# A change to a kernel

A Trainium2 kernel in raw Bass. Each change is traced through the code before it is run; then its result is given, and at the end why.

## The inputs

The reference program's inputs, by name, type and shape:

~~~text
x: float32 [32, 128, 128]
ctx_512: float32 [32, 128, 64]
L0_attn_W_qkv: float32 [128, 384]
L0_attn_W_out: float32 [128, 128]
L0_xattn_ln1_g: float32 [128]
L0_xattn_ln1_b: float32 [128]
L0_xattn_ln2_g: float32 [128]
L0_xattn_ln2_b: float32 [128]
L0_xattn_a1_wq: float32 [16, 128, 32]
L0_xattn_a1_wk: float32 [16, 128, 32]
L0_xattn_a1_wv: float32 [16, 128, 32]
L0_xattn_a1_li1_w: float32 [512, 128]
L0_xattn_a1_li1_b: float32 [128]
L0_xattn_a1_lnx_g: float32 [128]
L0_xattn_a1_lnx_b: float32 [128]
L0_xattn_a1_lny_g: float32 [128]
L0_xattn_a1_lny_b: float32 [128]
L0_xattn_a1_ln3_g: float32 [128]
L0_xattn_a1_ln3_b: float32 [128]
L0_xattn_a1_li2_w: float32 [128, 512]
L0_xattn_a1_li2_b: float32 [512]
L0_xattn_a1_li3_w: float32 [512, 128]
L0_xattn_a1_li3_b: float32 [128]
L0_xattn_a2_wq: float32 [16, 128, 32]
L0_xattn_a2_wk: float32 [16, 64, 32]
L0_xattn_a2_wv: float32 [16, 64, 32]
L0_xattn_a2_li1_w: float32 [512, 128]
L0_xattn_a2_li1_b: float32 [128]
L0_xattn_a2_lnx_g: float32 [128]
L0_xattn_a2_lnx_b: float32 [128]
L0_xattn_a2_lny_g: float32 [64]
L0_xattn_a2_lny_b: float32 [64]
L0_xattn_a2_ln3_g: float32 [128]
L0_xattn_a2_ln3_b: float32 [128]
L0_xattn_a2_li2_w: float32 [128, 512]
L0_xattn_a2_li2_b: float32 [512]
L0_xattn_a2_li3_w: float32 [512, 128]
L0_xattn_a2_li3_b: float32 [128]
L0_ffn_gate_w: float32 [8, 128]
L0_ffn_experts_gate_up: float32 [8, 352, 128]
L0_ffn_experts_down: float32 [8, 128, 176]
L0_ffn_shared_gate_w: float32 [352, 128]
L0_ffn_shared_up_w: float32 [352, 128]
L0_ffn_shared_down_w: float32 [128, 352]
L0_ffn_shared_expert_gate_w: float32 [1, 128]
L1_attn_w_attn: float32 [384, 128]
L1_attn_b_attn: float32 [384]
L1_attn_w_proj: float32 [128, 128]
L1_attn_b_proj: float32 [128]
L1_attn_w_fc: float32 [512, 128]
L1_attn_b_fc: float32 [512]
L1_attn_w_mlp_proj: float32 [128, 512]
L1_attn_b_mlp_proj: float32 [128]
L1_xattn_Wq: float32 [128, 1024]
L1_xattn_Wk: float32 [64, 1024]
L1_xattn_Wv: float32 [64, 1024]
L1_xattn_Wo: float32 [1024, 128]
L1_xattn_bo: float32 [128]
L1_ffn_gate_w: float32 [8, 128]
L1_ffn_rms_w: float32 [128]
L1_ffn_W1: float32 [8, 352, 128]
L1_ffn_W2: float32 [8, 352, 128]
L1_ffn_W3: float32 [8, 128, 352]
L2_attn_Wq: float32 [256, 128]
L2_attn_Wk: float32 [256, 128]
L2_attn_Wv: float32 [1024, 128]
L2_attn_Wo: float32 [128, 1024]
L2_xattn_Wq: float32 [128, 128]
L2_xattn_bq: float32 [128]
L2_xattn_Wk: float32 [64, 128]
L2_xattn_bk: float32 [128]
L2_xattn_Wv: float32 [64, 128]
L2_xattn_bv: float32 [128]
L2_ffn_w1: float32 [8, 512, 128]
L2_ffn_w2: float32 [8, 128, 256]
L2_ffn_router_w: float32 [8, 128]
L3_attn_Wq: float32 [128, 128]
L3_attn_bq: float32 [128]
L3_attn_Wk: float32 [128, 128]
L3_attn_bk: float32 [128]
L3_attn_Wv: float32 [128, 128]
L3_attn_bv: float32 [128]
L3_xattn_Wq: float32 [128, 128]
L3_xattn_bq: float32 [128]
L3_xattn_Wk: float32 [64, 128]
L3_xattn_bk: float32 [128]
L3_xattn_Wv: float32 [64, 128]
L3_xattn_bv: float32 [128]
L3_ffn_router_w: float32 [8, 128]
L3_ffn_w1: float32 [8, 256, 128]
L3_ffn_w2: float32 [8, 128, 256]
~~~

## The kernel

This version passes the check below. Parts that the changes do not touch are left out, as marked.

~~~python
import itertools
import math
from contextlib import ExitStack
import numpy as np
import concourse.bass as bass
from concourse import mybir
F32 = mybir.dt.float32
BF16 = mybir.dt.bfloat16
U32 = mybir.dt.uint32
I32 = mybir.dt.int32
ALU = mybir.AluOpType
ACT = mybir.ActivationFunctionType
AX_X = mybir.AxisListType.X
P = 128
CTX = 64
HEADS = 16
BANK = 512
# ... lines 18 to 20 left out
EXPERTS = 8
# ... lines 22 to 27 left out
ROWS = 2 * HALF_ROWS
# ... lines 29 to 33 left out
def lines(name, **k):
# ... lines 35 to 45 left out
def heads(name, dense=False, **k):
# ... lines 47 to 80 left out
def experts(name, chunks, **k):
# ... lines 82 to 101 left out
def sparse(name, size, np, pace, **k):
# ... lines 103 to 117 left out
    return dict(kind="single", name=name, group=4, ctx="plain", adds=("x",), store="x",
                norm_eps=None, affine=False, out_bias=False,
                weights=[("wq", P, P), ("wk", CTX, P), ("wv", CTX, P), ("bq", P, 1), ("bk", P, 1),
                         ("bv", P, P)])
def cosine(name):
    return dict(kind="cosine", name=name, group=4, ctx=None, adds=("x",), store="x",
                norm_eps=None, affine=False, out_bias=False,
                weights=[("wq", P, P), ("wkv", P, 2 * P), ("bq", P, 1), ("bkv", P, 2 * P)])
PARTS = [
# ... lines 127 to 142 left out
    sparse("L2_ffn", 128, 2, 1.5),
    cosine("L3_attn"),
    single("L3_cross"),
    sparse("L3_ffn", 128, 2, 1.2, func=ACT.Gelu, gated=False, routing="top"),
]
for p, follower in zip(PARTS, PARTS[1:]):
# ... lines 149 to 155 stand in the diff
CONSTS_BF = [("ident", P), ("causal", P), ("window", P), ("before", P), ("ones", P)]
def columns(fields):
    at, place = 0, {}
    for f in fields:
        place[f[0]] = (at, f[-2] if len(f) == 3 else P, f[-1])
        at += f[-1]
# ... lines 162 to 177 left out
def signal_counts(p):
    n = dict(z_ready=1, zt_ps=1, zt_ready=1, tail_read=1, tail_step=tail_steps(p), tail_done=1)
    if p["store"] != "xo":
        n.update(tail_var=1, tail_rstd=1)
        if p["name"] == "L0_attn":
            n.update(tail_var=2, tail_rstd=2)
    if p["norm_eps"] or p.get("rms_eps"):
        n.update(front_stats=1, front_aggr=1, front_var=1, front_rstd=1)
        if p.get("rms_eps"):
            n.update(front_sq=2)
# ... lines 188 to 201 stand in the diff
        n.update(proj_ps=per, proj_ev=per, s_ps=2, s_max=2, mx_ps=2, mx_ev=2, st_ps=2, p_exp=4, pv_ps=2,
                 p_rec=2 if p["dense"] else 4, o_norm=2, o_ps=1, cleared=1 / 16)
        if p["mask"]:
            n.update(p_mask=4)
        if p["mask"] == "window":
            n.update(p_cut=4)
# ... lines 208 to 211 left out
    elif p["kind"] == "narrow":
        n.update(qk_ps=2, qk_ev=2, kb_ready=4, s_ps=8, s_max=8, n_max=8, p_exp=8, p_rec=2, t_ps=8,
                 t_ev=8, pv_ps=2, o_norm=2, ot_ps=2, o_ev=2, v_ps=2, v_ev=2, o_ps=2)
    elif p["kind"] == "sparse":
        each, once = TILES // STEPS, 1 / STEPS
        n.update(gate_ps=1, logits=1, top=1, top_at=1, index=1, hot=1, chosen=1, counted=1, run=1,
                 rank_ps=1, ranked=1, picked=1, place=1, slot=1, scattered0=64, scattered1=64, count_ps=2 * once,
                 table=2 * TABLE * once, moved=10 * once, shifted=once, w_exp=once, w_den=once, w_rec=once, w_ready=once,
                 xt_ps=each, xt_ev=each, up_ps=each, act_ev=each, t_ps=each, t_ev=each, y_ps=each, y_ev=each,
                 comb=1 + p["shared"] + p["twice"])
# ... lines 222 to 233 left out
        n.update(up_ps=4, act_ev=4, y_ps=1)
    elif p["kind"] == "single":
        n.update(q_ps=1, k_ps=1, q_ev=1, k_ev=1, v_ps=1, v_ev=1, s_ps=1, s_max=1, s_read=1,
                 p_exp=1, p_sum=1, p_rec=1, t_ps=1, t_ev=1, pv_ps=1, ctx_in0=8, ctx_in1=8)
# ... lines 238 to 240 left out
        n.update(kv_ps=2, kv_ev=2, kcs=1, q_ps=1, q_ev=1, qcs=1, o_ps=1, kvb_ps=1, kvb_ev=1)
    return n
class After:
    def __init__(self, base, per_step):
        self.base, self.n = base, per_step
    def __call__(self, i, k):
        return self.base + k if isinstance(i, int) and i == 0 else i * self.n + (self.base + k)
def bcast(ap, axis, count):
    ap = ap.unsqueeze(axis)
    shape = list(ap.shape)
    shape[axis] = count
    return ap.to_broadcast(shape)
def run_tailed(eng, steps, front, body, following, tail, unrolled=False):
# ... lines 254 to 269 left out
def build_program(nc, x, ctx, ctx_t, consts, consts_bf, weights, out, parts, batch):
    with ExitStack() as stack:
        def sb(name, shape, dt=F32):
            return stack.enter_context(nc.sbuf_tensor(name, shape, dt))
        state = {n: sb(f"{n}_state", [P, batch, P]) for n in ("x", "a", "xo")}
# ... lines 275 to 280 left out
        def const(name):
            at, _, n = const_place[name]
            return const_sb[:, at:at + n]
        def const_bf(name):
            at, _, n = const_bf_place[name]
            return const_bf_sb[:, at:at + n]
        ident = const("ident")
# ... lines 288 to 307 left out
        ARENA = 18 * 1024 + 256
        arena = sb("arena", [P, ARENA])
# ... lines 310 to 313 left out
        psum_all = stack.enter_context(nc.psum_tensor("banks", [P, 8 * BANK], F32))
        psum = [psum_all[:, b * BANK:(b + 1) * BANK] for b in range(8)]
# ... lines 316 to 318 left out
        sem = {n: stack.enter_context(nc.semaphore(n)) for n in names}
# ... lines 320 to 326 left out
        afters = []
# ... lines 328 to 331 left out
        def weight(l, name):
            at, rows, n = columns(parts[l]["weights"])[0][name]
            return blocks[l % 2][0:rows, at:at + n]
# ... lines 335 to 355 left out
                eng.wait_ge(sem["tail_read"], afters[l - 1]["tail_read"](batch // parts[l - 1]["group"], 0))
        def rows_done(eng, l, upto):
            if l:
                g, n = parts[l - 1]["group"], (upto + parts[l - 1]["group"] - 1) // parts[l - 1]["group"]
                if parts[l - 1].get("late") and n > GROUPS:
                    eng.wait_ge(sem["late_done"], afters[l - 1]["late_done"](n - GROUPS, 0))
                else:
                    eng.wait_ge(sem["tail_done"], afters[l - 1]["tail_done"](n, 0))
# ... lines 364 to 367 left out
        def dve_early_front(eng, l):
            if early_front(l):
                rows_done(eng, l, parts[l]["group"])
                dve_front_stats(eng, l, 0)
                dve_front_norm(eng, l, 0)
        def pool_early_front(eng, l):
            if early_front(l):
                pool_front_rstd(eng, l, 0)
# ... lines 376 to 381 left out
                def cut(n):
                    at[0] += n
                    assert at[0] <= ARENA, (p["name"], at[0])
                    return arena[:, at[0] - n:at[0]]
# ... lines 386 to 496 left out
                eng.wait_ge(sem["zt_ready"], after["zt_ready"](0, j))
                for t in range(4):
                    ins = eng.transpose(psum[4][:, t * P:(t + 1) * P], rows[:, 4 * j + t, :], ident)
                ins.then_inc(sem["zt_ps"], 1)
            def gate(j):
                eng.wait_ge(sem["zt_ready"], after["zt_ready"](0, j + 1))
# ... lines 503 to 525 left out
                eng.wait_ge(sem["zt_ready"], after["zt_ready"](0, j + 1))
# ... lines 527 to 565 left out
                eng.wait_ge(sem["t_ev"], after["t_ev"](0, k))
                if k == 0:
                    eng.wait_ge(sem["zt_ready"], after["zt_ready"](0, STEPS))
# ... lines 569 to 571 left out
                ins.then_inc(sem["t_ps"], 1)
            def down(k, at):
                eng.wait_ge(sem["t_ev"], after["t_ev"](0, k + 1))
# ... lines 575 to 626 left out
                eng.wait_ge(sem["zt_ps"], after["zt_ps"](0, j + 1))
                if p["rms_eps"]:
                    eng.activation(b.zt[j % rings][:, :], psum[4][:, :], ACT.Identity, scale=weight(l, "gx"))\
                       .then_inc(sem["zt_ready"], 1)
                else:
                    eng.activation(b.zt[j % rings][:, :], psum[4][:, :], ACT.Copy).then_inc(sem["zt_ready"], 1)
# ... lines 633 to 658 left out
                        eng.wait_ge(sem["t_ps"], after["t_ps"](0, k - 1))
# ... lines 660 to 662 left out
                eng.wait_ge(sem["t_ps"], after["t_ps"](0, k + 1))
# ... lines 664 to 666 left out
                   .then_inc(sem["t_ev"], 1)
# ... lines 668 to 738 left out
        def pool_gather(eng, l, i, ts=range(4)):
# ... lines 740 to 744 left out
                    eng.wait_ge(sem["tail_read"], after["tail_read"](i - 2, 1))
# ... lines 746 to 790 left out
        def pool_late_rows(eng, l, n):
            i = GROUPS + n // 2
            if late_before(l) and i < STEPS:
                pool_gather(eng, l - 1, i, range(2 * (n % 2), 2 * (n % 2) + 2))
            if late_before(l) and n >= 3 and n % 2 and GROUPS <= i - 1 < STEPS:
                pool_late_rstd(eng, l - 1, i - 1)
        def dve_late_rows(eng, l, n):
            if late_before(l) and n >= 3 and n % 2 and (n - 3) // 2 < GROUPS:
                dve_late_sum(eng, l - 1, GROUPS + (n - 3) // 2)
            if late_before(l) and n >= 4 and n % 2 == 0 and (n - 4) // 2 < GROUPS:
                dve_late_norm(eng, l - 1, GROUPS + (n - 4) // 2)
# ... lines 802 to 949 left out
                    eng.wait_ge(sem["t_ps"], after["t_ps"](0, k - 1))
# ... lines 951 to 1058 left out
                def cut(n):
                    at[0] += n
                    assert at[0] <= ARENA
                    return arena[:, at[0] - n:at[0]]
# ... lines 1063 to 1087 left out
            def projected(count):
                eng.wait_ge(sem["proj_ev"], after["proj_ev"](0, count))
# ... lines 1090 to 1104 left out
                ins.then_inc(sem["zt_ps"], 1)
# ... lines 1106 to 1111 left out
                    eng.wait_ge(sem["zt_ready"], after["zt_ready"](0, j + 1))
# ... lines 1113 to 1117 left out
                    eng.wait_ge(sem["zt_ready"], after["zt_ready"](0, j + 2))
# ... lines 1119 to 1133 left out
                ins.then_inc(sem["proj_ps"], 1)
# ... lines 1135 to 1147 left out
                eng.wait_ge(sem["p_exp"], after["p_exp"](0, 2 * n))
# ... lines 1149 to 1157 left out
                ins.then_inc(sem["s_ps"], 1)
            def transposed_max(n):
                eng.wait_ge(sem["s_max"], after["s_max"](0, n + 1))
                eng.transpose(psum[7][:, 2 * P:3 * P], b.max[:, n % 2, :], ident).then_inc(sem["mx_ps"], 1)
            def scores_t(n):
                eng.wait_ge(sem["s_max"], after["s_max"](0, n + 1))
# ... lines 1164 to 1179 left out
                eng.wait_ge(sem["o_norm"], after["o_norm"](0, n))
# ... lines 1181 to 1184 left out
                second(n).then_inc(sem["pv_ps"], 1)
# ... lines 1186 to 1211 left out
            def output(i):
                chunks = 1 if p["dense"] else 4
                eng.wait_ge(sem["o_norm"], after["o_norm"](0, 2 * i + 2))
                for e in range(2):
                    for c in range(chunks):
                        ins = eng.matmul(psum[7][:, e * P:(e + 1) * P], b.o_t[:, i % 2, e, c, :],
                                         weight(l, "wo")[:, c * P:(c + 1) * P], start=(c == 0), stop=(c == chunks - 1))
                ins.then_inc(sem["o_ps"], 1)
# ... lines 1220 to 1227 left out
                eng.wait_ge(sem["zt_ready"], after["zt_ready"](0, j + 1))
# ... lines 1229 to 1241 left out
                        eng.wait_ge(sem["tail_read"], after["tail_read"](0, i - 1))
# ... lines 1243 to 1255 left out
                        eng.wait_ge(sem["zt_ready"], after["zt_ready"](0, i + 3))
# ... lines 1257 to 1266 left out
            eng.wait_ge(sem["tail_read"], after["tail_read"](0, groups - 1))
# ... lines 1268 to 1274 left out
                eng.wait_ge(sem["proj_ps"], after["proj_ps"](0, m + 1))
# ... lines 1276 to 1299 left out
                ins.then_inc(sem["proj_ev"], 1)
# ... lines 1301 to 1309 left out
                eng.wait_ge(sem["zt_ps"], after["zt_ps"](0, j + 1))
# ... lines 1311 to 1314 left out
                ins.then_inc(sem["zt_ready"], 1)
# ... lines 1316 to 1319 left out
            eng.wait_ge(sem["cleared"], after["cleared"](0, 1))
# ... lines 1321 to 1332 left out
                    eng.wait_ge(sem["pv_ps"], after["pv_ps"](0, n - 1))
# ... lines 1334 to 1336 left out
                       .then_inc(sem["p_exp"], 1)
# ... lines 1338 to 1353 left out
                eng.wait_ge(sem["s_ps"], after["s_ps"](0, n + 1))
# ... lines 1355 to 1357 left out
                                  b.s[:, :, :, :], AX_X, ALU.max).then_inc(sem["s_max"], 1)
            def reciprocals(n, half):
                if half == 0:
                    eng.wait_ge(sem["pv_ps"], after["pv_ps"](0, n + 1))
# ... lines 1362 to 1366 left out
                ins.then_inc(sem["p_rec"], 1)
            def normalise(n):
                i, e = n // 2, n % 2
                cols = P if p["dense"] else BANK
                eng.wait_ge(sem["p_rec"], after["p_rec"](0, (n + 1) * (1 if p["dense"] else 2)))
                eng.tensor_tensor(b.o_t[:, i % 2, e, :, :],
                                  psum[4][:, 0:cols].rearrange("p (c t) -> p c t", t=P),
                                  b.rec[:, 0:cols].rearrange("p (c t) -> p c t", t=P), ALU.mult)\
                   .then_inc(sem["o_norm"], 1)
# ... lines 1376 to 1380 left out
                eng.wait_ge(sem["o_ps"], after["o_ps"](0, i + 1))
# ... lines 1382 to 1387 left out
            eng.memset(b.max[:, :, :], 0.0).then_inc(sem["cleared"], 1)
# ... lines 1389 to 1392 left out
            eng.wait_ge(sem["cleared"], after["cleared"](0, 1))
# ... lines 1394 to 1443 left out
                eng.wait_ge(sem["p_exp"], after["p_exp"](0, k + 1))
# ... lines 1445 to 1447 left out
                        eng.wait_ge(sem["pv_ps"], after["pv_ps"](0, n - 1))
# ... lines 1449 to 1484 left out
                def cut(n):
                    at[0] += n
                    assert at[0] <= ARENA, (p["name"], at[0])
                    return arena[:, at[0] - n:at[0]]
# ... lines 1489 to 1505 left out
        def lines_z(j):
            return z_t[:, j % 2 * 2 * P:(j % 2 + 1) * 2 * P]
# ... lines 1508 to 1521 left out
            def shared_bank():
                eng.wait_ge(sem["zt_ready"], after["zt_ready"](0, used["zt"]))
                eng.wait_ge(sem["proj_ev"], after["proj_ev"](0, used["items"]))
                eng.wait_ge(sem["tail_read"], after["tail_read"](0, used["outs"]))
            def transposed_x(j):
                shared_bank()
                rows_done(eng, l, 2 * j + 2)
                for t in range(2):
                    ins = eng.transpose(psum[7][:, t * P:(t + 1) * P], state["x"][:, 2 * j + t, :], ident)
                ins.then_inc(sem["zt_ps"], 1)
                used["zt"] += 1
# ... lines 1533 to 1566 left out
            def transposes(n, g):
                t = 4 * n + g
                eng.wait_ge(sem["p_norm"], after["p_norm"](0, 2 * n + g // 2 + 1))
                eng.wait_ge(sem["t_ev"], after["t_ev"](0, max(t - 1, 0)))
                for h in range(4):
                    ins = eng.transpose(psum[4 + g % 2][:, h * P:(h + 1) * P], b.probs[:, n % 3, 4 * g + h, :],
                                        ident)
                ins.then_inc(sem["t_ps"], 1)
# ... lines 1575 to 1658 left out
        def act_lines(eng, l):
# ... lines 1660 to 1662 left out
            def transposed_x(j):
                eng.wait_ge(sem["zt_ps"], after["zt_ps"](0, j + 1))
                eng.activation(lines_z(j), psum[7][:, 0:2 * P], ACT.Copy).then_inc(sem["zt_ready"], 1)
            def projected(what, j, c):
# ... lines 1667 to 1674 left out
                elif p["taylor"]:
                    for s in range(2):
                        ins = eng.activation(b.q[:, s, :, :, :], both, ACT.Identity,
                                             scale=const("halves")[:, s:s + 1])
# ... lines 1679 to 1681 left out
            def exps(n, half):
                hs = slice(8 * half, 8 * half + 8)
                dst = b.probs[:, n % 3, hs, :]
# ... lines 1685 to 1692 left out
            def transposed(n, g):
                eng.wait_ge(sem["t_ps"], after["t_ps"](0, 4 * n + g + 1))
                eng.activation(b.probs_t[:, 4 * g:4 * g + 4, :],
                               psum[4 + g % 2][:, :].rearrange("p (h t) -> p h t", h=4), ACT.Copy)\
                   .then_inc(sem["t_ev"], 1)
# ... lines 1698 to 1712 left out
            for n in range(batch + 1):
                i, e = n // 2, n % 2
                items = line_items(p, i, e) if n < batch else []
                row, more = 0 < n <= batch, n + 1 < batch
# ... lines 1717 to 1745 left out
        def dve_lines(eng, l):
            p, after, b = parts[l], afters[l], LineBuffers(parts[l])
            groups = batch // 2
            def shift(n, half):
                k, hs = 2 * n + half, slice(8 * half, 8 * half + 8)
                eng.wait_ge(sem["s_ps"], after["s_ps"](0, n + 1))
                eng.tensor_reduce(b.max[:, hs], b.s[:, hs, :], AX_X, ALU.max).then_inc(sem["s_max"], 1)
                eng.wait_ge(sem["s_max"], after["s_max"](0, k + 1))
                if n >= 3 and half == 0:
                    eng.wait_ge(sem["t_ps"], after["t_ps"](0, 4 * (n - 2)))
                eng.tensor_tensor(b.probs[:, n % 3, hs, :], b.s[:, hs, :], bcast(b.max[:, hs], 2, P),
                                  ALU.subtract).then_inc(sem["s_read"], 1)
            def masked(n, half):
                eng.wait_ge(sem["s_read"], after["s_read"](0, 2 * n + half + 1))
                dst = b.probs[:, n % 3, 8 * half:8 * half + 8, :]
                eng.scalar_tensor_tensor(out=dst, in0=dst, scalar=1.0, in1=bcast(const("lower"), 1, 8),
                                         op0=ALU.add, op1=ALU.mult).then_inc(sem["s_mask"], 1)
            def sums(n, half):
                k, hs = 2 * n + half, slice(8 * half, 8 * half + 8)
                ready = "s_mask" if p["taylor"] else "p_exp"
                eng.wait_ge(sem[ready], after[ready](0, k + 1))
                eng.tensor_reduce(b.sum[:, hs], b.probs[:, n % 3, hs, :], AX_X, ALU.add).then_inc(sem["p_sum"], 1)
                eng.wait_ge(sem["p_sum"], after["p_sum"](0, k + 1))
                total = b.sum
                if p["taylor"]:
                    eng.tensor_tensor(b.den[:, hs], b.sum[:, hs], const("tiny")[:, 0:8], ALU.add)\
                       .then_inc(sem["p_eps"], 1)
                    eng.wait_ge(sem["p_eps"], after["p_eps"](0, k + 1))
                    total = b.den
                if n >= 2:
                    eng.wait_ge(sem["p_norm"], after["p_norm"](0, 2 * (n - 2) + half + 1))
                eng.reciprocal(b.rec[:, n % 2, hs], total[:, hs]).then_inc(sem["p_rec"], 1)
# ... lines 1778 to 1782 left out
            def added(i):
                eng.wait_ge(sem["o_ps"], after["o_ps"](0, i + 1))
# ... lines 1785 to 1807 left out
        def pool_lines(eng, l):
            p, after, b = parts[l], afters[l], LineBuffers(parts[l])
            def normalise(n, half):
                k, hs = 2 * n + half, slice(8 * half, 8 * half + 8)
                probs = b.probs[:, n % 3, hs, :]
                eng.wait_ge(sem["p_rec"], after["p_rec"](0, k + 1))
                eng.tensor_tensor(probs, probs, bcast(b.rec[:, n % 2, hs], 2, P), ALU.mult)\
                   .then_inc(sem["p_norm"], 1)
            for n in range(batch + 2):
                if n == batch + 1:
                    pool_early_front(eng, l + 1)
                if n < batch:
                    normalise(n, 0)
                    normalise(n, 1)
# ... lines 1822 to 1827 stand in the diff
                def cut(n):
                    at[0] += n
                    return arena[:, at[0] - n:at[0]]
                self.q, self.k, self.probs_t = (cut(BANK).rearrange("p (e t) -> p e t", e=4) for _ in range(3))
                self.probs, self.v = (cut(2 * BANK).rearrange("p (r e t) -> p r e t", r=2, e=4) for _ in range(2))
                self.ctx = cut(2 * BANK).rearrange("p (r n) -> p r n", r=2)
                self.max, self.sum = (cut(4) for _ in range(2))
                self.rec = cut(4 * 4).rearrange("p (r e) -> p r e", r=4)
        block = stack.enter_context(nc.Block())
        @block.sync
        def _(eng):
# ... lines 1839 to 1847 left out
            eng.dma_start(arena[:, 0:const_bf_cols], consts_bf).then_inc(consts_in, 16)
            load_weights(0)
            eng.dma_start(state["x"][:, :, :], x.rearrange("b s c -> s b c")).then_inc(x_in, 16)
            eng.wait_ge(primed, 1)
            flat = xd.rearrange("(p r) c -> p (r c)", p=P)
            for at in range(0, ROWS, ZERO_COLS):
                eng.dma_start(flat[:, at:at + ZERO_COLS].rearrange("p (n c) -> p n c", c=BANK),
                              bcast(zeros[:, :], 1, ZERO_COLS // BANK)).then_inc(zeroed, 16)
            for l, p in enumerate(parts):
# ... lines 1857 to 1861 left out
                if p["kind"] == "lines" and p["ctx"]:
                    b = LineBuffers(p)
                    for j in range(steps):
                        if j == 2:
                            spare_block(l)
                        if j >= 2:
                            eng.wait_ge(sem["s_ps"], after["s_ps"](0, 2 * j - 2))
                        if j >= 4:
                            eng.wait_ge(sem["pv_ps"], after["pv_ps"](0, 4 * j - 12))
# ... lines 1871 to 2091 left out
            def __init__(self):
                self.h = arena[:, 0:2 * 4 * BANK].rearrange("p (b c n) -> p b c n", b=2, c=4)
                self.zt = (z_t, y_t)
# ... lines 2095 to 2202 left out
            def transposed_x(j):
                rows_done(eng, l, 4 * j + 4)
                eng.wait_ge(sem["zt_ready"], after["zt_ready"](0, j))
                for t in range(4):
                    ins = eng.transpose(psum[4][:, t * P:(t + 1) * P], state["x"][:, 4 * j + t, :], ident)
                ins.then_inc(sem["zt_ps"], 1)
# ... lines 2209 to 2224 left out
            def scores(i):
                eng.wait_ge(sem["q_ev"], after["q_ev"](0, i + 1))
                eng.wait_ge(sem["k_ev"], after["k_ev"](0, i + 1))
                eng.wait_ge(sem["s_read"], after["s_read"](0, i))
                for e in range(4):
                    ins = eng.matmul(psum[3][:, e * P:(e + 1) * P], b.q[:, e, :], b.k[:, e, :],
                                     start=True, stop=True)
                ins.then_inc(sem["s_ps"], 1)
# ... lines 2233 to 2238 left out
            def values(i):
                eng.wait_ge(sem["t_ev"], after["t_ev"](0, i + 1))
                eng.wait_ge(sem["v_ev"], after["v_ev"](0, i + 1))
                if i >= 2:
                    eng.wait_ge(sem["tail_read"], after["tail_read"](0, i - 1))
                for e in range(4):
                    ins = eng.matmul(psum[6 + i % 2][:, e * P:(e + 1) * P], b.probs_t[:, e, :], b.v[:, i % 2, e, :],
                                     start=True, stop=True)
                ins.then_inc(sem["pv_ps"], 1)
# ... lines 2248 to 2266 left out
            def transposed_x(j):
                eng.wait_ge(sem["zt_ps"], after["zt_ps"](0, j + 1))
                eng.wait_ge(sem["q_ps"], after["q_ps"](0, j))
                eng.activation(z_t[:, :], psum[4][:, :], ACT.Copy).then_inc(sem["zt_ready"], 1)
# ... lines 2271 to 2344 left out
        class CosineBuffers:
            def __init__(self):
                def cut(n, m):
                    return arena[:, n * BANK:(n + m) * BANK]
                self.kv = cut(0, 2).rearrange("p (e n) -> p e n", e=4)
                self.q, self.q_cos, self.q_sin, self.k_cos, self.k_sin, self.kv_cos, self.kv_sin = (
                    cut(n, 1).rearrange("p (e t) -> p e t", e=4) for n in range(2, 9))
        COSINE_STEPS = batch // 4
        def pe_cosine(eng, l):
            after, b = afters[l], CosineBuffers()
            def transposed_x(j):
                rows_done(eng, l, 4 * j + 4)
                eng.wait_ge(sem["zt_ready"], after["zt_ready"](0, j))
                for t in range(4):
                    ins = eng.transpose(psum[4][:, t * P:(t + 1) * P], state["x"][:, 4 * j + t, :], ident)
                ins.then_inc(sem["zt_ps"], 1)
            def project(j):
# ... lines 2362 to 2379 left out
            def output(i):
                eng.wait_ge(sem["kvb_ev"], after["kvb_ev"](0, i + 1))
                eng.wait_ge(sem["qcs"], after["qcs"](0, i + 1))
                if i >= 2:
                    eng.wait_ge(sem["tail_read"], after["tail_read"](0, i - 1))
                for e in range(4):
                    at = psum[6 + i % 2][:, e * P:(e + 1) * P]
                    eng.matmul(at, b.q_cos[:, e, :], b.kv_cos[:, e, :], start=True, stop=False)
                    ins = eng.matmul(at, b.q_sin[:, e, :], b.kv_sin[:, e, :], start=False, stop=True)
                ins.then_inc(sem["o_ps"], 1)
# ... lines 2390 to 2401 left out
            def transposed_x(j):
                eng.wait_ge(sem["zt_ps"], after["zt_ps"](0, j + 1))
                eng.wait_ge(sem["q_ps"], after["q_ps"](0, j))
                eng.activation(z_t[:, :], psum[4][:, :], ACT.Copy).then_inc(sem["zt_ready"], 1)
# ... lines 2406 to 2417 left out
        def dve_cosine(eng, l):
            after, b = afters[l], CosineBuffers()
            def kv_out(j):
                if j:
                    eng.wait_ge(sem["kvb_ps"], after["kvb_ps"](0, j))
                for pair in range(2):
                    eng.wait_ge(sem["kv_ps"], after["kv_ps"](0, 2 * j + pair + 1))
                    eng.tensor_tensor(b.kv[:, 2 * pair:2 * pair + 2, :],
                                      psum[pair][:, :].rearrange("p (e n) -> p e n", e=2),
                                      bcast(weight(l, "bkv"), 1, 2), ALU.add).then_inc(sem["kv_ev"], 1)
# ... lines 2428 to 2431 left out
            def states_out(i):
                eng.wait_ge(sem["kvb_ps"], after["kvb_ps"](0, i + 1))
                if i:
                    eng.wait_ge(sem["o_ps"], after["o_ps"](0, i))
                diagonal = bcast(const("diagonal"), 1, 4)
                eng.tensor_tensor(b.kv_cos, quads(3), diagonal, ALU.mult)
                eng.tensor_tensor(b.kv_sin, quads(5), diagonal, ALU.mult).then_inc(sem["kvb_ev"], 1)
            def tail_add(i):
                eng.wait_ge(sem["o_ps"], after["o_ps"](0, i + 1))
# ... lines 2441 to 2458 left out
        def pool_cosine(eng, l):
            after, b = afters[l], CosineBuffers()
            def q_weights(j):
                eng.wait_ge(sem["q_ev"], after["q_ev"](0, j + 1))
                if j:
                    eng.wait_ge(sem["o_ps"], after["o_ps"](0, j))
                eng.tensor_tensor(b.q_cos, b.q, bcast(const("cos_row"), 1, 4), ALU.mult)
                eng.tensor_tensor(b.q_sin, b.q, bcast(const("sin_row"), 1, 4), ALU.mult).then_inc(sem["qcs"], 1)
# ... lines 2467 to 2478 left out
                if i + 1 < COSINE_STEPS:
                    q_weights(i + 1)
        @block.tensor
        def _(eng):
            first_start(eng)
# ... lines 2484 to 2490 stand in the diff
        def _(eng):
# ... lines 2492 to 2498 stand in the diff
        def _(eng):
            eng.wait_ge(consts_in, 32)
            eng.tensor_copy(const_bf_sb[:, :], arena[:, 0:const_bf_cols]).then_inc(consts_cast, 1)
            first_start(eng)
            for l, p in enumerate(parts):
                weights_here(eng, l)
# ... lines 2505 to 2511 stand in the diff
        def _(eng):
            for n, signal in sem.items():
                if not n.startswith(LANDINGS):
                    eng.sem_inc(signal, 1)
            for e, col in eps_col.items():
                eng.memset(col[:, :], e)
            eng.memset(zeros[:, :], 0.0)
# ... lines 2519 to 2525 stand in the diff
def const_arrays():
    row, col = np.arange(P)[:, None], np.arange(P)[None, :]
    theta = (np.float32(np.pi / 2) * np.arange(P, dtype=np.float32) / np.float32(P)).astype(np.float32)
    cos, sin = np.cos(theta).astype(np.float32), np.sin(theta).astype(np.float32)
# ... lines 2530 to 2536 stand in the diff
         "region": np.broadcast_to(region, (P, 2 * EXPERTS)),
         "yplace": np.broadcast_to(np.repeat(np.arange(2) * HALF * P, EXPERTS) - region, (P, 2 * EXPERTS)),
         "tile_no": np.broadcast_to(np.repeat(np.arange(HALF), EXPERTS), (P, HALF * EXPERTS)),
         "cos_row": np.broadcast_to(cos, (P, P)), "sin_row": np.broadcast_to(sin, (P, P)),
         "cos_col": cos[:, None], "sin_col": sin[:, None]}
    causal = np.where(col <= row, 0.0, NEG)
# ... lines 2543 to 2547 left out
def weight_arrays(name, a):
    def rows(w):
# ... lines 2550 to 2554 left out
    def col(v):
        return v[:, None]
    def projected(w):
        return w.transpose(1, 0, 2).reshape(w.shape[1], -1)
# ... lines 2559 to 2587 left out
    valued = [(8 * h + c, 8 * h + 4 + c) for h in range(2) for c in range(4)]
# ... lines 2589 to 2591 left out
    if name in ("L0_self", "L0_cross"):
        t = "L0_xattn_a1_" if name == "L0_self" else "L0_xattn_a2_"
        wk, wv = (np.pad(projected(a[t + n]), ((0, P - a[t + n].shape[1]), (0, 0))) for n in ("wk", "wv"))
# ... lines 2595 to 2610 left out
    if name == "L1_attn":
        bias = a["L1_attn_b_attn"]
# ... lines 2613 to 2618 left out
    if name == "L1_cross":
        wq, wk, wv = (a["L1_xattn_" + n].reshape(-1, HEADS, 64).transpose(1, 2, 0) for n in ("Wq", "Wk", "Wv"))
        wo = a["L1_xattn_Wo"].reshape(HEADS, 64, P)
        scored = [(c, c + 8) for c in range(8)]
        return dict(wq=np.concatenate([np.concatenate([wq[x], wq[y]], 0) for x, y in scored], 1),
                    wk=np.concatenate([diagonal_pair(wk[x], wk[y]) for x, y in scored], 1),
                    wv=np.concatenate([diagonal_pair(wv[x], wv[y]) for x, y in valued], 1),
                    wo=np.concatenate([np.concatenate([wo[x], wo[y]], 0) for x, y in valued], 1),
                    bo=wide(a["L1_xattn_bo"]))
    if name == "L1_ffn":
        w = routed(zip(a["L1_ffn_W1"], a["L1_ffn_W2"]), a["L1_ffn_W3"], *pieces)
        return dict(experts=w, gate=a["L1_ffn_gate_w"].T, gx=col(a["L1_ffn_rms_w"]))
    if name == "L2_attn":
        order = [8 * c + 2 * g + s for g in range(4) for c in range(2) for s in range(2)]
# ... lines 2633 to 2639 stand in the diff
                    bk=col(a[t + "bk"]), bv=wide(a[t + "bv"]))
    if name == "L2_ffn":
        inner = a["L2_ffn_w1"].shape[1] // 2
        w = routed([(e[:inner], e[inner:]) for e in a["L2_ffn_w1"]], a["L2_ffn_w2"], *pieces)
        return dict(experts=w, gate=a["L2_ffn_router_w"].T)
    if name == "L3_attn":
# ... lines 2646 to 2679 left out
~~~

## The check

Each version is built for the chip and then run in the instruction-level simulator with its race detector on. The run must end, and the outputs must be finite and agree with the reference within bounds. A version can fail by a data race, a semaphore race, a deadlock, NaN or inf, wrong values, a read of memory that it has not written, or a refusal by the build. The simulator fills memory that was never written with NaN and refuses most reads of bytes that still belong to an earlier tile.

## Change 1, to the kernel above

~~~diff
--- before.py
+++ after.py
@@ -149,7 +149,7 @@
     if p["kind"] == "sparse":
         p["late"] = follower["kind"] in ("heads", "lines", "cosine")
 SOURCE = {"L0_self": "a", "L0_mlp1": "xo", "L0_cross": "a", "L0_mlp2": "xo", "L1_mlp": "xo"}
-CONSTS = [("ident", P), ("take", 4 * P), ("halves", 2), ("tiny", 8), ("ones", 32), ("eighths", P), ("slots", 4), ("first", P), ("lower", P), ("heads16", 16), ("heads8", 8), ("heads4", 4), ("heads2", 2),
+CONSTS = [("ident", P), ("take", 4 * P), ("halves", 2), ("tiny", 8), ("ones", 32), ("eighths", P), ("slots", 4), ("first", P), ("lower", P), ("upper", P), ("heads16", 16), ("heads8", 8), ("heads4", 4), ("heads2", 2),
           ("diagonal", P), ("iota", 8),
           ("region", 2 * EXPERTS), ("yplace", 2 * EXPERTS), ("tile_no", HALF * EXPERTS),
           ("cos_row", P), ("sin_row", P), ("cos_col", 1), ("sin_col", 1)]
@@ -188,14 +188,14 @@
     if p["ctx"]:
         n.update(ctx_in=16)
     if p["kind"] == "lines":
-        items = 6 if p["taylor"] else 4
-        n.update(proj_ps=items, proj_ev=items, s_ps=2, s_read=4, p_sum=4, p_rec=4, p_norm=4, t_ps=8, t_ev=8,
-                 pv_ps=4, o_ev=4, o_ps=1)
         del n["z_ready"]
         if p["taylor"]:
-            n.update(s_mask=4, p_eps=4)
+            n.update(proj_ps=6, proj_ev=6, cleared=1 / 16, s_ps=2, s_read=4, s_mask=4, pv_ps=4, p_eps=2, p_rec=2,
+                     o_norm=2, t_ps=4, t_ev=4, o_ps=1)
         else:
-            n.update(s_max=4, p_exp=4, fold_ps=1 / 16, fold_ev=1 / 16, ctx_in0=24, ctx_in1=24)
+            n.update(proj_ps=4, proj_ev=4, s_ps=2, s_read=4, p_sum=4, p_rec=4, p_norm=4, t_ps=8, t_ev=8,
+                     pv_ps=4, o_ev=4, o_ps=1, s_max=4, p_exp=4, fold_ps=1 / 16, fold_ev=1 / 16, ctx_in0=24,
+                     ctx_in1=24)
             del n["ctx_in"]
     elif p["kind"] == "heads":
         per = len(items_of(p))
@@ -1822,6 +1822,241 @@
                 if n % 2 and n >= 3:
                     pool_tail_rstd(eng, l, (n - 3) // 2)
                 pool_late_rows(eng, l, n)
+        SUMMED = 65
+        SERIES_BANKS = ((0, 7), (7, 14), (14, 16))
+        class SeriesBuffers:
+            def __init__(self):
+                at = [0]
+                def cut(n):
+                    at[0] += n
+                    assert at[0] <= ARENA
+                    return arena[:, at[0] - n:at[0]]
+                self.q = cut(2 * 4 * P).rearrange("p (s c e t) -> p s c e t", s=2, c=2, e=2)
+                self.k = cut(4 * P).rearrange("p (c e t) -> p c e t", c=2, e=2)
+                self.v = cut(2 * 2 * HEADS * SUMMED).rearrange("p (j e h n) -> p j e h n", j=2, e=2, n=SUMMED)
+                self.probs_t = cut(2 * HEADS * P).rearrange("p (r h t) -> p r h t", r=2, t=P)
+                self.den, self.rec = (cut(HEADS) for _ in range(2))
+                self.o = cut(HEADS * 64).rearrange("p (h n) -> p h n", n=64)
+                self.o_t = cut(2 * 8 * P).rearrange("p (r c t) -> p r c t", r=2, t=P)
+                self.s = psum_all[:, 0:4 * BANK].rearrange("p (h t) -> p h t", t=P)
+                self.sums = psum_all[:, 4 * BANK:7 * BANK].rearrange("p (b n) -> p b n", b=3)[:, :, 0:7 * SUMMED]\
+                    .rearrange("p b (h n) -> p b h n", n=SUMMED)
+        def series_items(i, e):
+            if i + 1 == batch // 2:
+                return []
+            return [("v", i + 1, c) for c in range(4)] if e else [("k", i + 1, 0), ("q", i + 1, 0)]
+        SERIES_FIRST = [("k", 0, 0), ("q", 0, 0)] + [("v", 0, c) for c in range(4)]
+        def pe_series(eng, l):
+            after, b = afters[l], SeriesBuffers()
+            groups = batch // 2
+            used = dict(zt=0, items=0, outs=0)
+            def shared_bank():
+                eng.wait_ge(sem["zt_ready"], after["zt_ready"](0, used["zt"]))
+                eng.wait_ge(sem["proj_ev"], after["proj_ev"](0, used["items"]))
+                eng.wait_ge(sem["tail_read"], after["tail_read"](0, used["outs"]))
+            def transposed_x(j):
+                shared_bank()
+                rows_done(eng, l, 2 * j + 2)
+                for t in range(2):
+                    ins = eng.transpose(psum[7][:, t * P:(t + 1) * P], state["x"][:, 2 * j + t, :], ident)
+                ins.then_inc(sem["zt_ps"], 1)
+                used["zt"] += 1
+            def project(what, j, c):
+                shared_bank()
+                if what == "v":
+                    ins = eng.matmul(psum[7][:, :], lines_z(j)[:, c // 2 * P:(c // 2 + 1) * P],
+                                     weight(l, "wv")[:, c % 2 * BANK:(c % 2 + 1) * BANK], start=True, stop=True)
+                else:
+                    w = weight(l, "wk" if what == "k" else "wq")
+                    for n in range(2):
+                        ins = eng.matmul(psum[7][:, n * 2 * P:(n + 1) * 2 * P], w[:, n * P:(n + 1) * P], lines_z(j),
+                                         start=True, stop=True)
+                ins.then_inc(sem["proj_ps"], 1)
+                used["items"] += 1
+            def scores(n):
+                j, e = n // 2, n % 2
+                eng.wait_ge(sem["s_read"], after["s_read"](0, 2 * n))
+                eng.wait_ge(sem["t_ev"], after["t_ev"](0, max(2 * (n - 1), 0)))
+                eng.wait_ge(sem["proj_ev"], after["proj_ev"](0, 2 if j == 0 else 6 * j + 2))
+                for c in range(2):
+                    for s in range(2):
+                        for g in range(4):
+                            rows, h = slice(32 * g, 32 * g + 32), 4 * g + 2 * c + s
+                            ins = eng.matmul(b.s[:, h, :], b.k[rows, c, e, :], b.q[rows, s, c, e, :],
+                                             start=True, stop=True)
+                ins.then_inc(sem["s_ps"], 1)
+            def values(n, half):
+                j, e = n // 2, n % 2
+                eng.wait_ge(sem["s_mask"], after["s_mask"](0, 2 * n + half + 1))
+                if half == 0:
+                    eng.wait_ge(sem["proj_ev"], after["proj_ev"](0, 6 * j + 6))
+                    eng.wait_ge(sem["cleared"], after["cleared"](0, 1))
+                    eng.wait_ge(sem["o_norm"], after["o_norm"](0, n))
+                for h in range(8 * half, 8 * half + 8):
+                    ins = eng.matmul(b.sums[:, h // 7, h % 7, :], b.probs_t[:, n % 2, h, :], b.v[:, j % 2, e, h, :],
+                                     start=True, stop=True)
+                ins.then_inc(sem["pv_ps"], 1)
+            def transposes(n):
+                eng.wait_ge(sem["o_norm"], after["o_norm"](0, n + 1))
+                if n + 1 < batch:
+                    eng.wait_ge(sem["s_read"], after["s_read"](0, 2 * (n + 1) + 1))
+                eng.wait_ge(sem["t_ev"], after["t_ev"](0, 2 * n))
+                for half in range(2):
+                    for c in range(4):
+                        h = 8 * half + 2 * c
+                        ins = eng.transpose(psum[half][:, c * P:(c + 1) * P],
+                                            b.o[:, h:h + 2, :].rearrange("p h n -> p (h n)"), ident)
+                    ins.then_inc(sem["t_ps"], 1)
+            def output(i, e):
+                n = 2 * i + e
+                eng.wait_ge(sem["t_ev"], after["t_ev"](0, 2 * n + 2))
+                if e == 0:
+                    shared_bank()
+                for c in range(8):
+                    ins = eng.matmul(psum[7][:, e * P:(e + 1) * P], b.o_t[:, n % 2, c, :],
+                                     weight(l, "wo")[:, c * P:(c + 1) * P], start=(c == 0), stop=(c == 7))
+                if e:
+                    ins.then_inc(sem["o_ps"], 1)
+                    used["outs"] += 1
+            transposed_x(0)
+            transposed_x(1)
+            for item in SERIES_FIRST[0:2]:
+                project(*item)
+            scores(0)
+            for item in SERIES_FIRST[2:6]:
+                project(*item)
+            for n in range(batch + 1):
+                i, e = n // 2, n % 2
+                items = series_items(i, e) if n < batch else []
+                if n + 1 < batch:
+                    scores(n + 1)
+                if e and items:
+                    project(*items[0])
+                if n < batch:
+                    values(n, 0)
+                if items:
+                    project(*items[e])
+                if n < batch:
+                    values(n, 1)
+                if items:
+                    project(*items[1 + e])
+                if e == 0 and i:
+                    output(i - 1, 0)
+                    output(i - 1, 1)
+                if n < batch:
+                    transposes(n)
+                if e and items:
+                    project(*items[3])
+                if e and i + 2 < groups:
+                    transposed_x(i + 2)
+        def act_series(eng, l):
+            after, b = afters[l], SeriesBuffers()
+            groups = batch // 2
+            seen = dict(items=0)
+            def transposed_x(j):
+                eng.wait_ge(sem["zt_ps"], after["zt_ps"](0, j + 1))
+                eng.activation(lines_z(j), psum[7][:, 0:2 * P], ACT.Copy).then_inc(sem["zt_ready"], 1)
+            def projected(what, j, c):
+                seen["items"] += 1
+                eng.wait_ge(sem["proj_ps"], after["proj_ps"](0, seen["items"]))
+                both = psum[7][:, :].rearrange("p (c e t) -> p c e t", c=2, e=2)
+                if what == "v":
+                    ins = eng.activation(b.v[:, j % 2, c // 2, c % 2 * 8:c % 2 * 8 + 8, 0:64],
+                                         psum[7][:, :].rearrange("p (h n) -> p h n", n=64), ACT.Copy)
+                elif what == "k":
+                    ins = eng.activation(b.k[:, :, :, :], both, ACT.Copy)
+                else:
+                    for s in range(2):
+                        ins = eng.activation(b.q[:, s, :, :, :], both, ACT.Identity,
+                                             scale=const("halves")[:, s:s + 1])
+                ins.then_inc(sem["proj_ev"], 1)
+            def squares(n, half):
+                hs = slice(8 * half, 8 * half + 8)
+                eng.wait_ge(sem["s_ps"], after["s_ps"](0, n + 1))
+                if n >= 2:
+                    eng.wait_ge(sem["pv_ps"], after["pv_ps"](0, 2 * (n - 2) + half + 1))
+                eng.activation(b.probs_t[:, n % 2, hs, :], b.s[:, hs, :], ACT.Square, bias=1.0, scale=0.25)\
+                   .then_inc(sem["s_read"], 1)
+            def transposed(n, half):
+                eng.wait_ge(sem["t_ps"], after["t_ps"](0, 2 * n + half + 1))
+                eng.wait_ge(sem["o_ps"], after["o_ps"](0, n // 2))
+                eng.activation(b.o_t[:, n % 2, 4 * half:4 * half + 4, :],
+                               psum[half][:, :].rearrange("p (c t) -> p c t", c=4), ACT.Copy)\
+                   .then_inc(sem["t_ev"], 1)
+            transposed_x(0)
+            transposed_x(1)
+            for item in SERIES_FIRST[0:2]:
+                projected(*item)
+            squares(0, 0)
+            squares(0, 1)
+            for item in SERIES_FIRST[2:6]:
+                projected(*item)
+            for n in range(batch):
+                i, e = n // 2, n % 2
+                items = series_items(i, e)
+                if n + 1 < batch:
+                    squares(n + 1, 0)
+                if e and items:
+                    projected(*items[0])
+                if n + 1 < batch:
+                    squares(n + 1, 1)
+                if items:
+                    projected(*items[e])
+                    projected(*items[1 + e])
+                transposed(n, 0)
+                transposed(n, 1)
+                if e and items:
+                    projected(*items[3])
+                if e and i + 2 < groups:
+                    transposed_x(i + 2)
+        def dve_series(eng, l):
+            after, b = afters[l], SeriesBuffers()
+            def masked(n, half):
+                eng.wait_ge(sem["s_read"], after["s_read"](0, 2 * n + half + 1))
+                dst = b.probs_t[:, n % 2, 8 * half:8 * half + 8, :]
+                eng.scalar_tensor_tensor(out=dst, in0=dst, scalar=1.0, in1=bcast(const("upper"), 1, 8),
+                                         op0=ALU.add, op1=ALU.mult).then_inc(sem["s_mask"], 1)
+            def normalise(n):
+                eng.wait_ge(sem["pv_ps"], after["pv_ps"](0, 2 * n + 2))
+                for k, (lo, hi) in enumerate(SERIES_BANKS):
+                    ins = eng.tensor_tensor(b.den[:, lo:hi], b.sums[:, k, 0:hi - lo, 64], const("tiny")[:, 0:hi - lo],
+                                            ALU.add)
+                ins.then_inc(sem["p_eps"], 1)
+                eng.wait_ge(sem["p_eps"], after["p_eps"](0, n + 1))
+                eng.reciprocal(b.rec, b.den).then_inc(sem["p_rec"], 1)
+                eng.wait_ge(sem["p_rec"], after["p_rec"](0, n + 1))
+                eng.wait_ge(sem["t_ps"], after["t_ps"](0, 2 * n))
+                for k, (lo, hi) in enumerate(SERIES_BANKS):
+                    ins = eng.tensor_tensor(b.o[:, lo:hi, :], b.sums[:, k, 0:hi - lo, 0:64],
+                                            bcast(b.rec[:, lo:hi], 2, 64), ALU.mult)
+                ins.then_inc(sem["o_norm"], 1)
+            eng.memset(b.v[:, :, :, :, 64:65], 1.0).then_inc(sem["cleared"], 1)
+            masked(0, 0)
+            masked(0, 1)
+            for n in range(batch + 2):
+                i, e = n // 2, n % 2
+                if n == batch + 1:
+                    dve_early_front(eng, l + 1)
+                if n + 1 < batch:
+                    masked(n + 1, 0)
+                if n < batch:
+                    normalise(n)
+                if n + 1 < batch:
+                    masked(n + 1, 1)
+                if e == 0 and i:
+                    eng.wait_ge(sem["o_ps"], after["o_ps"](0, i))
+                    dve_tail_add(eng, l, i - 1, psum[7][:, 0:2 * P].rearrange("p (e c) -> p e c", e=2))
+                    dve_tail_stats(eng, l, i - 1)
+                if e and i:
+                    dve_tail_norm(eng, l, i - 1)
+                dve_late_rows(eng, l, n)
+        def pool_series(eng, l):
+            for n in range(batch + 1):
+                if n == batch:
+                    pool_early_front(eng, l + 1)
+                if n % 2 == 0 and n:
+                    pool_tail_rstd(eng, l, n // 2 - 1)
+                pool_late_rows(eng, l, n)
         class SingleBuffers:
             def __init__(self):
                 at = [0]
@@ -2484,7 +2719,7 @@
             for l, p in enumerate(parts):
                 weights_here(eng, l)
                 results_read(eng, l)
-                {"lines": pe_lines, "experts": pe_experts,
+                {"lines": pe_series if p.get("taylor") else pe_lines, "experts": pe_experts,
                  "single": pe_single, "cosine": pe_cosine,
                  "sparse": pe_sparse, "heads": pe_heads}[p["kind"]](eng, l)
         @block.scalar
@@ -2492,7 +2727,7 @@
             first_start(eng)
             for l, p in enumerate(parts):
                 weights_here(eng, l)
-                {"lines": act_lines, "experts": act_experts,
+                {"lines": act_series if p.get("taylor") else act_lines, "experts": act_experts,
                  "single": act_single, "cosine": act_cosine,
                  "sparse": act_sparse, "heads": act_heads}[p["kind"]](eng, l)
         @block.vector
@@ -2505,7 +2740,7 @@
                 rows_done(eng, l, 4 * GROUPS if late_before(l) else batch)
                 if late_before(l):
                     results_read(eng, l)
-                {"lines": dve_lines, "experts": dve_experts,
+                {"lines": dve_series if p.get("taylor") else dve_lines, "experts": dve_experts,
                  "single": dve_single, "cosine": dve_cosine,
                  "sparse": dve_sparse, "heads": dve_heads}[p["kind"]](eng, l)
         @block.gpsimd
@@ -2519,7 +2754,7 @@
             eng.memset(minus_half[:, :], -0.5).then_inc(primed, 1)
             first_start(eng)
             for l, p in enumerate(parts):
-                {"lines": pool_lines, "sparse": pool_sparse, "heads": pool_heads,
+                {"lines": pool_series if p.get("taylor") else pool_lines, "sparse": pool_sparse, "heads": pool_heads,
                  "cosine": pool_cosine,
                  "single": pool_single,
                  "experts": pool_experts}[p["kind"]](eng, l)
@@ -2530,7 +2765,7 @@
     region = np.concatenate([np.arange(EXPERTS) * REGION + h * HALF_ROWS for h in range(2)])
     f = {"ident": row == col, "ones": np.ones((P, 32)), "first": (row == 0) & (col >= 0),
          "eighths": (col % 32 < 8) & (row >= 0), "slots": row % 32 // 8 == np.arange(4), "halves": row % 32 // 16 == np.arange(2), "tiny": np.full((P, 8), 2e-12),
-         "take": -1.0 * np.concatenate([(row % 32 == s) & (col >= 0) for s in range(4)], 1), "lower": col <= row, "heads16": row // 8 == np.arange(16),
+         "take": -1.0 * np.concatenate([(row % 32 == s) & (col >= 0) for s in range(4)], 1), "lower": col <= row, "upper": row <= col, "heads16": row // 8 == np.arange(16),
          "heads8": row // 16 == np.arange(8), "heads4": row // 32 == np.arange(4),
          "heads2": row // 64 == np.arange(2), "diagonal": row // 8 == col // 8,
          "iota": np.broadcast_to(np.arange(8), (P, 8)),
@@ -2633,7 +2868,7 @@
         wv = a["L2_attn_Wv"].reshape(HEADS, 64, P)[order]
         wo = a["L2_attn_Wo"].T.reshape(HEADS, 64, P)[order]
         return dict(wq=a["L2_attn_Wq"].T, wk=a["L2_attn_Wk"].T, wv=wv.reshape(-1, P).T,
-                    wo=np.concatenate([np.concatenate([wo[x], wo[y]], 0) for x, y in valued], 1))
+                    wo=np.concatenate([np.concatenate(wo[2 * c:2 * c + 2], 0) for c in range(8)], 1))
     if name in ("L2_cross", "L3_cross"):
         t = name[:2] + "_xattn_"
         return dict(wq=a[t + "Wq"], wk=a[t + "Wk"], wv=a[t + "Wv"], bq=col(a[t + "bq"]),
~~~

### Trace

1. The hunks, in order:
 - CONSTS gains `("upper", P)`, 512 more bytes per partition.
 - `signal_counts` splits the lines part into a taylor branch and the old one, using `cleared` and `o_norm`.
 - `SeriesBuffers` and four `*_series` functions are new. They use arena words, banks 0-3 for `b.s`, 4-6 for `b.sums`, 0-1 for output transposes and 7 for shared work.
 - Four dispatch tables choose them when `taylor` is set.
 - `const_arrays` gains `"upper"`.
 - L2_attn's `wo` is paired by consecutive ordered heads.

2. Constants and space. `"upper": row <= col` supplies the name before `const("upper")` reads it. The SBUF total cannot be formed from the printed lines. The arena cuts are 1024 (q) + 512 (k) + 4160 (v) + 4096 (probs_t) + 32 + 1024 (o) + 2048 (o_t) = 12896 words, against 18688. The assert holds.

3. Signal counts. `fold_ps=1 / 16` points to 16 steps of two rows, so 32 rows.
 - Projections: 6 first, then 2 + 4 for each of 15 groups, 96 = 6 × 16.
 - `s_read`, `s_mask` and `pv_ps` are two per row, 4 per step.
 - `p_eps`, `p_rec` and `o_norm` are one per row, 2 per step. `t_ps` and `t_ev` are two per row, 4 per step.
 - `o_ps` is one per group. `zt_ps` is 2 + 14 = 16. `cleared` is one in all.
 All agree with the `n.update` line, and `zt_ps` with the `dict` that opens `signal_counts`.

4. Scores and layout. `b.s[:, h, :]` is k.T q, so partitions are keys and columns queries; `row <= col` keeps key ≤ query. With h = 4g+2c+s, the bank is h//4 = g, and the row tile is also g. Could two row tiles write one bank together, which the Trainium skill's PSUM page says raises a collision? No: each bank has one row tile in this loop. Head order: position 4g+2c+s maps to `8 * c + 2 * g + s`, which is channel 128c+32g+16s divided by 16. The new `wo` pairs positions 2c and 2c+1, as `b.o[:, h:h+2, :]` with h = 8·half+2c does. The values agree.

5. Arithmetic. `ACT.Square, bias=1.0, scale=0.25` gives (1+x)², then `scalar=1.0` adds 1, giving 2(1+x+x²/2). Column 64 of v is 1, so column 64 of `b.sums` is the matching denominator; the factor 2 cancels and `tiny` is 2e-12. Seven heads × 65 = 455 words fit a bank, and h//7 gives 0..2 as in SERIES_BANKS. `tiny` has 8 columns and at most 7 are read. Each `tensor_tensor` takes one PSUM input.

6. First trips. PE issues `transposed_x(0)`, `transposed_x(1)`, k, q, `scores(0)`, then four v projections. ACT copies in that order with `squares(0, ...)` after q. `scores(0)` waits `proj_ev` 2, and `shared_bank` serialises bank 7.
 Trip 0: `scores(1)` needs `s_read` 2. `values(0, 0)` needs `s_mask` 1, `proj_ev` 6 and `cleared`. DVE's memset and two `masked` calls precede its loop. `normalise(0)` needs `pv_ps` 2. `transposes(0)` needs `o_norm` 1 and `s_read` 3; ACT gives 3 at `squares(1, 0)`.
 Trip 1: `scores(2)` needs `s_read` 4, `t_ev` 2 and `proj_ev` 8; the k and q of group 1 are items 7 and 8. This closes.

7. Banks 0-1 are shared by scores and transposes. Can `transposes(n)` overwrite unread scores of n+1? It waits `2 * (n + 1) + 1`, so ACT has read heads 0-7, exactly banks 0 and 1. `squares(n+1, 1)` may still run, but on banks 2-3. Conversely `scores(n+1)` waits `t_ev` 2n, so transposes through n-1 are copied out. While ACT copies half 0 from bank 0, PE writes half 1 into bank 1. For n = 31 the `s_read` wait is skipped, but `values(31, 1)` waited `s_mask`, which follows `s_read`.

8. Single buffers. `b.k` and `b.q` for group i+1 are written by ACT after `proj_ps` of a projection issued after `scores(2i+1)`. The Trainium skill's tensor page says matmuls start and complete in program order, so those reads are over. `b.v` slot (i+1)%2 was last read by `values(2i-1, 1)`, issued a trip before. `b.probs_t` reuse waits `pv_ps` 2(n-2)+half+1. `b.o` waits `t_ps` 2n. `b.sums` waits `o_norm` n. `b.o_t` waits `o_ps` n//2, and for n = 2i the slot's last reader is `output(i-1)`, which gives `o_ps` i.

9. The DVE chain in `normalise`: three adds, an increment on the last, a wait on `p_eps`; then `reciprocal` and a wait on `p_rec`. The vector page warns that same-engine reads need a semaphore, and both have one; the earlier adds precede the last on a strict FIFO. Rewriting `b.rec` for n+1 follows `pv_ps`, whose matmuls waited `o_norm` n+1.

10. The memset of column 64 and ACT's copy into `0:64` are unordered. Is that a race? The bytes are disjoint, and PE waits both `cleared` and `proj_ev`. The arena's earlier owner is covered through `rows_done(... 4 * GROUPS ...)` and `results_read`, whose body is left out; so is the place of the late gather's buffers. No printed line puts either in conflict.

11. Middle trip n = 4 (i = 2). PE: `scores(5)`, `values(4, 0)`, k, `values(4, 1)`, q, then `output(1, 0)` and `output(1, 1)` needing `t_ev` 6 and 8, given by ACT in trips 2 and 3. DVE: `masked(5, 0)`, `normalise(4)`, `masked(5, 1)`, then waits `o_ps` 2. `masked(5, 1)` needs only `squares(5, 1)`, which ACT issues before its projections. The next PE use of bank 7 waits `tail_read` 2, given by `dve_tail_add(eng, l, 1, ...)` in this trip. At odd trips `projected(*items[0])` sits between the two squares, matching the PE projection before `values(n, 0)`. No cycle appears.

12. Last trips and pool. At n = 32 PE runs `output(15, ...)` with `t_ev` 64; DVE adds and takes statistics at 32, normalises at 33. Pool's rstd for group i-1 comes at trip 2i, between DVE's trips 2i and 2i+1. Late work: sum at DVE trip 3, pool rstd at its trip 3, norm at DVE trip 4. `transposed_x(j)` issued at trip n needs n+5 rows, and by the row counts late rows are produced before that trip. The early front at pool trip 32 and DVE trip 33 forms no circle, since DVE reaches 33 without pool's last rstd.

13. Removed `p_norm`, `p_sum` and `o_ev` keys: printed users lie in the old line functions, no longer dispatched for taylor. The sync-side users in left-out lines cannot be judged.

14. Weighing: no fault follows from the printed lines. The riskiest new access is `transposes(n)` writing banks 0-1 while scores of n+1 occupy banks 0-3; `eng.wait_ge(sem["s_read"], after["s_read"](0, 2 * (n + 1) + 1))` closes it. What remains is SBUF room for 512 bytes and hidden arena ownership around the memset. A pass is forecast.

Verdict before the run: it passes the check (chance of passing: 77 in 100).

### Result

The version passed the check. It also gave the right result on a Trainium2 chip.

## Why change 1 passed

A near version failed with a data race:

~~~text
PsumBankConflict: PSUM bank conflict (core 0): PE WRITE(banks) and the earlier Activation READ(banks) both use PSUM bank 0, partitions 0-31, and nothing orders them: the earlier instruction is Activation instruction #2138 and engine PE is only synchronized with Activation instructions through #2137.
Prior Instruction I-44783 : ACT Activation wait:S[o_ps]>=96 out=[dt.float32@arena_set+10848:[[18688, 128], [1, 512]]] in=[dt.float32@banks_set:[[4096, 128], [1, 512]], 0, 1, 0] func=ActivationFunctionType.Copy  update:S[t_ev]++1
[cut]
~~~

From that version to this one:

~~~diff
--- before.py
+++ after.py
@@ -1901,4 +1901,5 @@
                 if n + 1 < batch:
                     eng.wait_ge(sem["s_read"], after["s_read"](0, 2 * (n + 1) + 1))
+                eng.wait_ge(sem["t_ev"], after["t_ev"](0, 2 * n))
                 for half in range(2):
                     for c in range(4):
~~~

The weakest place is the last row, in `transposes(n)`, where PE reuses banks 0 and 1 that ACT copies out in `transposed(n - 1, half)`. For n up to 30, `scores(n + 1)` runs earlier in the same trip and already waits `t_ev` 2n. At n = 31 no scores remain and the `s_read` wait is skipped, so only `eng.wait_ge(sem["t_ev"], after["t_ev"](0, 2 * n))`, with the value 62, holds PE back until both copies of row 30 are done.

The near version differs by that one line. Its message names an ACT Copy writing at arena word 10848, where `b.o_t` slot 0 begins (12896 - 2048), so an even row and half 0. With no items left in group 15, ACT issues `squares(31, 1)` and then `transposed(30, 0)`. PE knows the first through `s_mask`, matching #2137; the second matches #2138. The PE write is likely `transposes(31)`, since the message names only a write.

The rule is in the message and in the Trainium skill's PSUM page: a TensorE write and a ScalarE read of one bank and quadrant must be ordered. The page says the hardware raises an error and does not stall. The near version on a chip: not run.

The trace in hindsight. The forecast was right, but its reasons only partly reach the deciding line. Step 7 credits the order against ACT's copies to "`scores(n+1)` waits `t_ev` 2n", which holds up to n = 30. For n = 31 it checks only the score reads, and it never cites the `t_ev` wait inside `transposes`; step 14 names the `s_read` wait instead.

Step 8 is false in "issued a trip before": `values(2i-1, 1)` is in trip 2i-1 and the v projections for group i+1 start in trip 2i+1, two trips later. The order still holds.

Step 12's late rows "produced before that trip" rested on left-out code, as did the open doubts of steps 2, 10 and 13. The pass settles those doubts for the checker's run, and the chip run gave the right result.

To carry over. When a PSUM bank is shared by two producers and a wait in one of them orders the bank for the other, run the last trip, where the first producer is skipped, and check that the second has its own wait on the bank's reader.
